# A change to a kernel

A Trainium2 kernel in raw Bass. Each change is traced through the code before it is run; then its result is given, and at the end why.

## The inputs

From the reference program:

~~~python
kernel_name = 'mk_conv_preact_d4_conv_nhwc128_r2_569a6b'
~~~

The reference program's inputs, by name, type and shape:

~~~text
x: float32 [1, 256, 256, 64]
L0_conv_mask: float32 [1, 256, 256]
L0_conv_norm_g: float32 [64]
L0_conv_norm_b: float32 [64]
L0_conv_Wl: float32 [64, 64]
L0_conv_Wr: float32 [64, 64]
L0_conv_Wlg: float32 [64, 64]
L0_conv_Wrg: float32 [64, 64]
L0_conv_Wog: float32 [64, 64]
L0_conv_out_norm_g: float32 [64]
L0_conv_out_norm_b: float32 [64]
L0_conv_Wout: float32 [64, 64]
L1_conv_mask: float32 [1, 256, 256]
L1_conv_norm_w: float32 [64]
L1_conv_norm_b: float32 [64]
L1_conv_w_left: float32 [64, 64]
L1_conv_w_right: float32 [64, 64]
L1_conv_w_lgate: float32 [64, 64]
L1_conv_w_rgate: float32 [64, 64]
L1_conv_w_ogate: float32 [64, 64]
L1_conv_onorm_w: float32 [64]
L1_conv_onorm_b: float32 [64]
L1_conv_w_out: float32 [64, 64]
L2_conv_Wa1: float32 [64, 16]
L2_conv_ba1: float32 [16]
L2_conv_Wa2: float32 [64, 16]
L2_conv_ba2: float32 [16]
L2_conv_Wb1: float32 [64, 16]
L2_conv_bb1: float32 [16]
L2_conv_Wb2: float32 [64, 16]
L2_conv_bb2: float32 [16]
L2_conv_ln2_g: float32 [16]
L2_conv_ln2_b: float32 [16]
L2_conv_Wg: float32 [64, 64]
L2_conv_bg: float32 [64]
L2_conv_Wz: float32 [16, 64]
L2_conv_bz: float32 [64]
L3_conv_ln_in_w: float32 [64]
L3_conv_ln_in_b: float32 [64]
L3_conv_Wga: float32 [64, 64]
L3_conv_bga: float32 [64]
L3_conv_Wla: float32 [64, 64]
L3_conv_bla: float32 [64]
L3_conv_Wgb: float32 [64, 64]
L3_conv_bgb: float32 [64]
L3_conv_Wlb: float32 [64, 64]
L3_conv_blb: float32 [64]
L3_conv_ln_o_w: float32 [64]
L3_conv_ln_o_b: float32 [64]
L3_conv_Wgo: float32 [64, 64]
L3_conv_bgo: float32 [64]
L3_conv_Wlo: float32 [64, 64]
L3_conv_blo: float32 [64]
~~~

## The kernel

This version passes the check below. Parts that the changes do not touch are left out, as marked.

~~~python
from contextlib import ExitStack
import numpy as np
import concourse.bass as bass
from concourse import mybir
F32 = mybir.dt.float32
BF16 = mybir.dt.bfloat16
F16 = mybir.dt.float16
ALU = mybir.AluOpType
ACT = mybir.ActivationFunctionType
LN_SET = "natural_log_exp_and_others"
AXIS = mybir.AxisListType
P = 128
S = 256
C = 64
HALF = S // 2
CH = 512
NCH = HALF * S // CH
ROWS = CH // S
SEG = 16
SCH = SEG // ROWS
BODY = 2 * SCH
BATCH = 8
R_PART, R_ONE = 32, 96
QUAD = 32
EPS = 1e-5
SHARED = 16384
# ... lines 27 to 30 left out
        self.sem, self.base = handle, base
# ... lines 32 to 35 left out
def build(nc, a, out):
    with ExitStack() as ctx:
        def sb(name, shape, dt=F32):
            return ctx.enter_context(nc.sbuf_tensor(name, shape, dt))
        def counter(name, base=FIRST):
            return Counter(ctx.enter_context(nc.semaphore(name)), base)
        k = {
            "basis": sb("basis", [P, P]), "var_w": sb("var_w", [P, 2 * BATCH - 2 + QUAD]), "ident": sb("ident", [P, P]),
            "pool_w": sb("pool_w", [P, P]), "last_row": sb("last_row", [2, P]), "unit": sb("unit", [P, 3]),
            "gn": sb("gn", [P, 12]), "gn_stats": sb("gn_stats", [P, NCH, 6]),
            "vec": sb("vec", [P, NVEC]), "center": sb("center", [P, P]), "shift": sb("shift", [P, 1]),
            "w_out": sb("w_out", [P, P]),
            "out_bias": sb("out_bias", [P, 1]), "one": sb("one", [1, P]),
            "mask": sb("mask", [P, 2, 2, P]),
        }
        k["gn_sums"] = k["gn_stats"][:].rearrange("p a b -> p (a b)")[:, 0:2 * NCH].rearrange("p (a n) -> p a n", a=2)
        ps = [ctx.enter_context(nc.psum_tensor(f"ps{n}", [P, 2, 512], F32)) for n in range(4)]
        c = {n: counter(n) for n in (
            "fold_vec", "fold_mm", "fold_act", "stat_done", "z_done", "sq_done", "var_done", "log_done", "r_done", "r_part", "r_split", "spread_done",
            "xn_done", "hi_done", "lo_done", "proj_done", "gate_mm_done", "sig_done", "gate_done", "masked", "lr_done", "pair_read",
            "tr_done", "tr_copied", "tri_done", "packed", "o_copied", "o_stored", "o_moved",
            "ln_stat", "ln_root", "ln_scale", "centered", "scaled", "act_scaled", "wt_done", "wt_copied", "gated",
            "out_mm_done", "u_cleared", "out_gated", "x_new", "counted", "aggregated")}
        for n, ring in (("const_in", 1), ("x_in", 8), ("lr_out", 2), ("first_out", 2), ("gate_out", 4), ("lr_in", 2),
                        ("xc_in", 4), ("gc_in", 4), ("x_out", 4), ("r_moved", 2)):
            for i in range(ring):
                c[f"{n}{i}"] = counter(f"{n}{i}", 16)
        start_counters(nc, c, k, a)
        first_statistics(nc, a, c, k)
        x = a["x"]
        for n, kind in enumerate(("masked", "masked_bf16", "plain", "normed")):
# ... lines 67 to 75 left out
def first_statistics(nc, a, c, k):
    x, lasting = a["x"], ("basis", "var_w", "ident", "pool_w", "last_row", "unit", "one")
    wide = 4 * CH
    turns = HALF * S // wide
    with ExitStack() as ctx:
        xin = ctx.enter_context(nc.sbuf_tensor("xin", [P, 4, wide], F32))
        block = ctx.enter_context(nc.Block())
        @block.sync
        def _(sp):
            with sp.Fori(0, turns // 4) as t:
                for s in range(4):
                    sp.wait_ge(c["stat_done"].sem, c["stat_done"](t * 4 + s - 3))
                    sp.dma_start(xin[:, s, :], x[:, bass.ds((t * 4 + s) * wide, wide)]).then_inc(c[f"xc_in{s}"].sem, 16)
# ... lines 89 to 92 left out
        def _(dve):
            with dve.Fori(0, turns // 4) as t:
                for s in range(4):
                    load = c[f"xc_in{s}"]
                    dve.wait_ge(load.sem, load(t * 16 + 16))
                    for q in range(4):
                        last = dve.bn_stats(k["gn_stats"][:, bass.ds(t * 16 + s * 4 + q, 1), :].rearrange("p a b -> p (a b)"),
                                            xin[:, s, q * CH:(q + 1) * CH])
                    last.then_inc(c["stat_done"].sem, 1)
    for s in range(4):
        c[f"xc_in{s}"].advance(16 * turns // 4)
    c["stat_done"].advance(turns)
    c["const_in0"].advance(16 * len(lasting))
def layer(nc, n, kind, a, x, x_new, c, k, ps):
    low, HG = (BF16, 16) if kind == "masked_bf16" else (F32, 8)
    with nc.sbuf_tensor(f"shared{n}", [P, SHARED], F32) as shared:
        blocks = shared[:].bitcast(low).rearrange(f"p ({'l n' if kind == 'plain' else 'n l'} b s e) -> p l n b s e", l=2, n=2, b=2, s=S // SEG)
        layer_stages(nc, n, kind, a, x, x_new, shared, blocks, c, k, ps)
def layer_stages(nc, n, kind, a, x, x_new, shared, blocks, c, k, ps):
    normed_in = kind != "plain"
    masked = kind in ("masked", "masked_bf16")
    low = BF16 if kind == "masked_bf16" else F32
    H = 16 if kind == "plain" else C
    HG = 16 if low == BF16 else 8
    left_right = a[f"left_right{n}"]
    with ExitStack() as outer:
# ... lines 119 to 143 left out
        with ExitStack() as ctx:
            O = ctx.enter_context(nc.sbuf_tensor(f"O{n}", [P, 2, HALF, 2, H], F32))
            triangle(nc, n, not masked, low, H, HG, left_right, blocks, O, c, k, ps)
            output(nc, n, masked, H, O, shared, kept, x, a["gate"], x_new, c, k, ps)
class Fold:
    def __init__(self, nc, ctx, n, kind, a, c, k, ps, scratch=None):
# ... lines 150 to 201 left out
    def multiply_bias(self, pe):
        k = self.k
        pe.wait_ge(self.loaded.sem, self.loaded(16 * len(self.loads)))
        if self.masked:
            for kb in range(2):
                for ib in range(2):
                    at = kb * S + ib * P
# ... lines 209 to 260 left out
    def normed_weights(self, dve, beside):
# ... lines 262 to 277 left out
        step(dve.tensor_reduce(k["size"][:, 2:3], folded[:, CH:640], AXIS.X, ALU.max, apply_absolute_value=True))
# ... lines 279 to 281 left out
        step(dve.tensor_scalar(k["size_diag"][:], k["ident"][0:3, 0:3], k["size_t"][:], None, ALU.mult))
# ... lines 283 to 285 left out
        for group, (lo, hi) in enumerate(((0, S), (S, CH), (CH, 640))):
            step(dve.tensor_scalar(folded[:, lo:hi], folded[:, lo:hi], k["inverse"][:, group:group + 1], None, ALU.mult))
        parts = folded[:, 0:CH].rearrange("p (a g e) -> p a g e", a=2, g=2)
        step(dve.tensor_tensor(k["w_both"][:], parts[:, :, 0, :], parts[:, :, 1, :], ALU.add))
        for w, halves in ((k["w_both"][:].rearrange("p a e -> p (a e)"), k["w_heads"]), (folded[:, CH:640], k["w_gate"])):
# ... lines 291 to 293 left out
    def scale_output(self, dve):
# ... lines 295 to 297 left out
        if not self.masked:
            dve.wait_ge(mm.sem, mm(self.mm_of["bias"]))
            step(dve, dve.tensor_tensor(k["out_bias"][:], self.P_BIAS, vec[:, V_OUT_B:V_OUT_B + 1], ALU.add))
            step(dve, dve.tensor_scalar(k["w_out"][:], k["w_out"][:], vec[:, V_ON_G:V_ON_G + 1], None, ALU.mult))
# ... lines 302 to 316 left out
def store_part(sp, left_right, stage, seg, part, done):
    lr, kb, g = part // 4, part // 2 % 2, part % 2
    groups = left_right[lr].rearrange("n k b s e -> k n b s e")
    src = stage[:, g, kb, lr, 1:, :]
    dst = groups[:, 1:, kb, bass.ds(seg + g * (S // SEG // 2), 1), :].rearrange("k n s e -> k n (s e)")
    sp.dma_start(dst, src).then_inc(done.sem, 16)
def last_stage(blocks, low, groups):
    second = blocks[:, 0, 1] if low == BF16 else blocks[:, :, 1].rearrange("p l b s e -> p (l b) s e")
    return second.rearrange("p b s e -> p (b s e)").rearrange("p (g b l n e) -> p g b l n e", g=2, b=2, l=2, n=groups)
def store_first(sp, blocks, stage, seg, lr, g, done):
    src = stage[:, g, :, lr, 0, :]
# ... lines 328 to 334 stand in the diff
        def sb(name, shape, dt=F32):
            return ctx.enter_context(nc.sbuf_tensor(f"{name}_{n}", shape, dt))
        xs, zs, sq = sb("xs", [P, 8, CH]), sb("zs", [P, 16, CH]), sb("sq", [P, 2, CH])
        log_var, r, r_rest = sb("log_var", [P, P]), sb("r", [P, P]), sb("r_rest", [P, P])
        terms = sb("terms", [P, 3, P], BF16)
        r_terms = sb("r_terms", [P, 2, CH], BF16)
        xn, hi, lo = sb("xn", [P, 2, CH]), sb("hi", [P, 4, CH], F16), sb("lo", [P, 4, CH], F16)
        sig, gates = sb("sig", [P, 4, CH]), sb("gates", [P, 4, CH])
        paired = low == BF16
        stage0 = sb("stage0", [P, 2, 2, 2, C // HG, SEG * HG], low)
        stage = [stage0[:], last_stage(blocks, low, C // HG)]
# ... lines 346 to 348 left out
        pair_read = c["pair_read"] if masked else c["lr_done"]
        scratch = {}
        if not paired:
            free = blocks[:, 0, 0].rearrange("p b s e -> p (b s e)")
            scratch = {"w_raw": free[:, 0:640], "w_scaled": free[:, 640:1280], "b_rows": free[0:2, 1280:1920]}
            if masked:
                scratch["mask_in"] = free[:, 1920:1920 + 2 * S].rearrange("p (b i) -> p b i", b=2)
        fold = Fold(nc, ctx, n, kind, a, c, {**k, "spread_in": xn[:].rearrange("p a b -> p (a b)")}, ps, scratch)
        block = ctx.enter_context(nc.Block())
        bodies = NCH // BODY
        def pair(row, a):
            return PAIR[row].rearrange("p g (b a e) -> p (g b) a e", b=2, a=2)[:, :, a, :]
        def staged(b, q, row):
            at = q % SCH * ROWS + row
            return stage[b].rearrange("p g b l n (h i) -> p (g b) (l n h) i", h=HG)[:, :, :, at]
        def bodies_of(eng, step):
            with eng.Fori(0, bodies - 1) as i:
                for q in range(BODY):
                    step(i, q, lambda lead: True)
            for q in range(BODY):
                step(bodies - 1, q, lambda lead: q + lead < BODY)
        @block.sync
        def _(sp):
            def load(i, q):
                m = i * BODY + q
                sp.wait_ge(c["z_done"].sem, c["z_done"](m - 6))
                sp.dma_start(xs[:, q % 8:q % 8 + 2, :].rearrange("p a b -> p (a b)"),
                             x[:, bass.ds(m * CH, 2 * CH)]).then_inc(c[f"x_in{q % 8 // 2}"].sem, 16)
            def store_gate(i, q):
                m = i * BODY + q
                sp.wait_ge(c["gate_done"].sem, c["gate_done"](m + 2))
                sp.dma_start(gate[:, bass.ds(m * CH, 2 * CH)],
                             gates[:, q % 4:q % 4 + 2, :].rearrange("p a b -> p (a b)")).then_inc(c[f"gate_out{q % 4 // 2}"].sem, 16)
            def store_parts(i, q):
                if q % SCH < SEG_PARTS // 2:
                    seg = q // SCH - 1
                    if q % SCH == 0:
                        sp.wait_ge(c["lr_done"].sem, c["lr_done"]((i * BODY + q) * 2))
                        for lr in range(2):
                            for g in range(2):
# ... lines 389 to 406 stand in the diff
                    store_parts(i, q)
                if q % 2 == 1:
                    store_gate(i, q - 1)
            load(0, 0)
# ... lines 411 to 417 stand in the diff
                for q in range(BODY):
                    step(i, q, lambda lead: i * BODY + q + lead < NCH)
            sp.wait_ge(c["lr_done"].sem, c["lr_done"](NCH * 2))
            for lr in range(2):
                for g in range(2):
                    store_first(sp, blocks, stage[1], S // SEG // 2 - 1, lr, g, c["first_out1"])
            for s in range(2):
                sp.wait_ge(c[f"gate_out{s}"].sem, c[f"gate_out{s}"](16 * NCH // 4))
# ... lines 426 to 429 left out
        def _(pe):
            def center(i, q, bank, readers):
# ... lines 432 to 434 left out
                pe.wait_ge(c["sq_done"].sem, c["sq_done"](readers))
                pe.matmul(bank, k["center"][:], xs[:, q % 8, :], start=True, stop=True).then_inc(c["z_done"].sem, 1)
            def variance(i, q):
                m = i * BODY + q
                at = q % BATCH
                pe.wait_ge(c["sq_done"].sem, c["sq_done"](m + 1))
                if at == 0:
                    pe.wait_ge(c["log_done"].sem, c["log_done"](i * (BODY // BATCH) + q // BATCH))
                first = 2 * (BATCH - 1 - at)
                for quad in range(CH // P):
                    last = pe.matmul(VAR[quad * QUAD:quad * QUAD + QUAD, :], k["var_w"][:, first:first + QUAD],
                                     sq[:, q % 2, quad * P:quad * P + P], start=(at == 0), stop=(at == BATCH - 1))
                last.then_inc(c["var_done"].sem, 1)
            def spread(i, q):
                m = i * BODY + q
                b = q // BATCH
                moved = c[f"r_moved{b % 2}"]
                pe.wait_ge(moved.sem, moved((i * (BODY // BATCH // 2) + b // 2 + 1) * MOVES * 16))
                pe.wait_ge(c["xn_done"].sem, c["xn_done"](m))
                pe.matmul(R, k["spread"][:, q % BATCH, :], r_terms[:, b % 2, :], start=True, stop=True).then_inc(c["spread_done"].sem, 1)
            def heads(i, q, row):
                m = i * BODY + q
                if row == 0:
                    pe.wait_ge(c["lo_done"].sem, c["lo_done"](m + 1))
                pe.wait_ge(pair_read.sem, pair_read(m * 2 + row - 1))
                for kb in range(2):
                    at = row * S + kb * P
                    for step, (tokens, part) in enumerate(((hi, 0), (lo, 0), (hi, 1))):
                        for g in range(2):
                            half = slice(g * C, g * C + C)
                            last = pe.matmul(PAIR[row][:, g, kb * S:kb * S + S], tokens[half, q % 4, at:at + P],
                                             k["w_heads"][half, part, :], start=(step == 0), stop=(step == 2))
# ... lines 467 to 473 left out
            def step(i, q, more):
                if more(NORM):
                    spread(i, q + NORM)
                if more(CENTER):
                    center(i, q + CENTER, Z, i * BODY + q + CENTER)
                if more(VARIANCE):
                    variance(i, q + VARIANCE)
# ... lines 481 to 487 left out
            for q in range(CENTER):
# ... lines 489 to 491 left out
                for part in between.get(q, ()):
                    part(pe)
                if q >= CENTER - NORM:
                    spread(0, q - (CENTER - NORM))
# ... lines 496 to 498 left out
        def _(act):
            def square(i, q, bank):
                m = i * BODY + q
                act.wait_ge(c["z_done"].sem, c["z_done"](m + 1))
                act.wait_ge(c["xn_done"].sem, c["xn_done"](m - 15))
                act.activation(zs[:, q % 16, :], bank, ACT.Identity, bias=k["shift"][:])
                act.wait_ge(c["var_done"].sem, c["var_done"](m - 1))
                act.activation(sq[:, q % 2, :], bank, ACT.Square, bias=k["shift"][:]).then_inc(c["sq_done"].sem, 1)
            def root(i, b):
                batch = i * (BODY // BATCH) + b
                act.preload_act_table_set(LN_SET)
                act.wait_ge(c["var_done"].sem, c["var_done"](batch * BATCH + BATCH))
                act.activation(log_var[:], VAR, ACT.Ln, bias=k["unit"][:, 2:3]).then_inc(c["log_done"].sem, 1)
                act.wait_ge(c["log_done"].sem, c["log_done"](batch + 1))
                act.wait_ge(c["r_split"].sem, c["r_split"](batch))
                act.activation(r[:], log_var[:], ACT.Exp, scale=-0.5).then_inc(c["r_done"].sem, 1)
            def gate_pair(i, q, row):
                m = i * BODY + q
                slot = (2 * q + row) % 4
                act.wait_ge(c["proj_done"].sem, c["proj_done"](m * 2 + row + 1))
                act.wait_ge(c["lr_done"].sem, c["lr_done"](m * 2 + row - 3))
                act.activation(sig[:, slot, :].rearrange("p (c e) -> p c e", c=4), pair(row, 0),
                               ACT.Sigmoid, scale=k["largest"][:, 0:1]).then_inc(c["sig_done"].sem, 1)
            def step(i, q, more):
# ... lines 523 to 532 stand in the diff
                act.activation(gates[:, q % 4, :], GATE, ACT.Sigmoid, scale=k["largest"][:, 2:3]).then_inc(c["gate_done"].sem, 1)
            fold.root(act)
            act.wait_ge(fold.done.sem, fold.done(8))
            for q in range(CENTER):
                square(0, q, AHEAD_Z[q % 2])
                if q == BATCH:
                    root(0, 0)
            step(0, 0, lambda lead: True)
            with act.Fori(0, bodies - 2) as i:
                for q in range(1, 1 + BODY):
                    step(i, q, lambda lead: True)
            for q in range(1, 2 * BODY):
                step(bodies - 2, q, lambda lead: q + lead < 2 * BODY)
        @block.vector
        def _(dve):
            parts = c["r_part"]
            def split_high(i, b):
                batch = i * (BODY // BATCH) + b
                moved = c[f"r_moved{(b - 1) % 2}"]
                dve.wait_ge(moved.sem, moved((i * (BODY // BATCH // 2) + (b - 1) // 2 + 1) * MOVES * 16))
                dve.wait_ge(c["r_done"].sem, c["r_done"](batch + 1))
                dve.tensor_copy(terms[:, 0, :], r[:]).then_inc(parts.sem, 1)
                dve.wait_ge(parts.sem, parts(batch * R_PARTS + 1))
                dve.tensor_tensor(r_rest[:], r[:], terms[:, 0, :], ALU.subtract).then_inc(parts.sem, 1)
            def split_low(i, b):
                batch = i * (BODY // BATCH) + b
                dve.wait_ge(parts.sem, parts(batch * R_PARTS + 2))
                dve.tensor_copy(terms[:, 1, :], r_rest[:]).then_inc(parts.sem, 1)
                dve.wait_ge(parts.sem, parts(batch * R_PARTS + 3))
                dve.tensor_tensor(terms[:, 2, :], r_rest[:], terms[:, 1, :], ALU.subtract).then_inc(c["r_split"].sem, 1)
            def clear_r_terms():
                dve.memset(r_terms[:], 0.0).then_inc(c["r_part"].sem, 1)
                dve.wait_ge(c["r_part"].sem, c["r_part"](1))
                dve.memset(r_terms[R_ONE:R_ONE + 1, :, :], 1.0).then_inc(c["r_part"].sem, 1)
                c["r_part"].advance(2)
            def norm(i, q):
                m = i * BODY + q
                dve.wait_ge(c["spread_done"].sem, c["spread_done"](m + 1))
                dve.wait_ge(c["lo_done"].sem, c["lo_done"](m - 1))
                if masked:
                    dve.wait_ge(c["gate_mm_done"].sem, c["gate_mm_done"](m - 3))
                    dve.tensor_tensor(hi[:, q % 4, :], zs[:, q % 16, :], R, ALU.mult).then_inc(c["hi_done"].sem, 1)
                dve.tensor_tensor(xn[:, q % 2, :], zs[:, q % 16, :], R, ALU.mult).then_inc(c["xn_done"].sem, 1)
# ... lines 576 to 579 left out
            def left_and_right(i, q):
# ... lines 581 to 585 left out
                for row in range(ROWS):
                    factor = sig[:, (2 * q + row) % 4, :].rearrange("p (c e) -> p c e", c=4)
                    dst = factor if masked else staged(b, q, row)
                    dve.wait_ge(c["sig_done"].sem, c["sig_done"](m * 2 + row + 1))
                    dve.scalar_tensor_tensor(dst, pair(row, 1),
                                             k["largest"][:, 1:2], factor, ALU.mult, ALU.mult).then_inc(pair_read.sem, 1)
            def step(i, q, more):
                if more(NORM):
                    norm(i, q + NORM)
                for split, lead in zip((split_high, split_low), SPLIT):
                    if more(lead) and (q + lead) % BATCH == 0:
                        split(i, (q + lead) // BATCH)
# ... lines 598 to 604 left out
            for q in range(NORM):
# ... lines 606 to 608 left out
        def _(pool):
            def mask_pair(i, q, row):
                m = i * BODY + q
                b = q // SCH
                if q % SCH == 0 and row == 0:
                    pool.wait_ge(c[f"lr_out{b}"].sem, c[f"lr_out{b}"](i * 16 * SEG_PARTS))
                    pool.wait_ge(c[f"first_out{b}"].sem, c[f"first_out{b}"](i * 64))
                pool.wait_ge(c["pair_read"].sem, c["pair_read"](m * 2 + row + 1))
                product = sig[:, (2 * q + row) % 4, :].rearrange("p (a e) -> p a e", a=4)
                by_g = k["mask"][:].rearrange("p g b i -> p (g b) i")
                mk = by_g[:, :, bass.ds(m * ROWS + row, 1)].to_broadcast([P, 4, P])
                pool.tensor_tensor(staged(b, q, row), product, mk,
                                   ALU.mult).then_inc(c["lr_done"].sem, 1)
            def mask_rows(i, q):
                m = i * BODY + q
                b = q // SCH
                if q % SCH == 0:
                    pool.wait_ge(c[f"lr_out{b}"].sem, c[f"lr_out{b}"](i * 16 * SEG_PARTS))
# ... lines 627 to 637 stand in the diff
                pool.wait_ge(c["hi_done"].sem, c["hi_done"](m + 1))
                pool.tensor_tensor(lo[:, q % 4, :], xn[:, q % 2, :], hi[:, q % 4, :], ALU.subtract).then_inc(c["lo_done"].sem, 1)
            def step(i, q, more):
                if more(NORM):
                    low_part(i, q + NORM)
                if paired:
                    mask_rows(i, q)
                elif masked:
                    for row in range(ROWS):
                        mask_pair(i, q, row)
            for q in range(NORM):
                low_part(0, q)
            bodies_of(pool, step)
    fold.finish()
    for s in range(4):
        c[f"x_in{s}"].advance(16 * NCH // 8)
    for s in range(2):
        c[f"gate_out{s}"].advance(16 * NCH // 4)
        c[f"lr_out{s}"].advance(16 * SEG_PARTS * (bodies - s))
        c[f"first_out{s}"].advance(64 * bodies)
    batches = NCH // BATCH
    for name in ("log_done", "r_done", "r_split"):
        c[name].advance(batches)
    c["r_part"].advance(R_PARTS * batches)
    for s in range(2):
        c[f"r_moved{s}"].advance(16 * MOVES * batches // 2)
    for name in ("z_done", "sq_done", "var_done", "spread_done", "xn_done", "hi_done", "lo_done", "gate_mm_done", "gate_done"):
        c[name].advance(NCH)
    for name in ("proj_done", "sig_done", "lr_done") + (("pair_read",) if masked else ()):
        c[name].advance(2 * NCH)
def project_plain(nc, n, HG, x, gate, kept, blocks, c, k, ps):
    with ExitStack() as ctx:
        def sb(name, shape, dt=F32):
            return ctx.enter_context(nc.sbuf_tensor(f"{name}_{n}", shape, dt))
        xs, xn = sb("xs", [P, 8, CH]), sb("xn", [P, 4, CH])
        biased, product, gates = sb("biased", [P, 2, 4, P]), sb("product", [P, 2, 4, C]), sb("gates", [P, 4, CH])
        TILES, GATE = [ps[0][:, q, :] for q in range(2)], [ps[1][:, q, :] for q in range(2)]
        block = ctx.enter_context(nc.Block())
        bodies = NCH // BODY
        @block.sync
        def _(sp):
            def load(i, q):
                m = i * BODY + q
                sp.wait_ge(c["xn_done"].sem, c["xn_done"](m - 7))
                sp.dma_start(xs[:, q % 8, :], x[:, bass.ds(m * CH, CH)]).then_inc(c[f"x_in{q % 8}"].sem, 16)
            def store(i, q):
                m = i * BODY + q
                sp.wait_ge(c["gate_done"].sem, c["gate_done"](m + 1))
                sp.dma_start(gate[:, bass.ds(m * CH, CH)], gates[:, q // 2 % 4, :]).then_inc(c[f"gate_out{q // 2 % 4}"].sem, 16)
# ... lines 687 to 701 left out
        def _(pe):
            with pe.Fori(0, bodies) as i:
                for q in range(BODY):
# ... lines 705 to 712 left out
                    pe.matmul(GATE[q % 2], k["w_proj"][:, CH:CH + P], xn[:, q % 4, :],
                              start=True, stop=True).then_inc(c["gate_mm_done"].sem, 1)
        @block.vector
        def _(dve):
            def affine(i, q):
# ... lines 718 to 721 left out
                dve.tensor_scalar(xn[:, q % 4, :], xs[:, q % 8, :], k["gn"][:, 6:7], k["gn"][:, 7:8],
                                  ALU.mult, ALU.add).then_inc(c["xn_done"].sem, 1)
            def multiply(i, q):
# ... lines 725 to 730 left out
                dve.wait_ge(c["lr_done"].sem, c["lr_done"](m - 1))
                dve.tensor_tensor(product[:, q % 2], biased[:, q % 2, :, 0:C], biased[:, q % 2, :, C:P],
                                  ALU.mult).then_inc(c["sig_done"].sem, 1)
# ... lines 734 to 744 left out
        def _(act):
            with act.Fori(0, bodies) as i:
                for q in range(BODY):
# ... lines 748 to 750 left out
                    for row in range(ROWS):
                        at = q % SCH * ROWS + row
                        segs = blocks[:].rearrange("p l n b (g s) (h i) -> p s (b g) (l n) h i", g=2, h=HG)[:, bass.ds(i * 2 + b, 1)]
                        dst = segs[:, :, :, :, :, at].rearrange("p a g m h -> p (a g) m h")
                        src = product[:, q % 2, 2 * row:2 * row + 2, :].rearrange("p b (g n h) -> p (b g) n h", g=2, h=HG)
                        last = act.activation(dst, src, ACT.Sigmoid)
                    last.then_inc(c["lr_done"].sem, 1)
# ... lines 758 to 762 left out
                    else:
                        dst = kept[:, bass.ds(i * (BODY // 2) + q // 2, 1), :].rearrange("p a b -> p (a b)")
# ... lines 765 to 767 left out
        c[f"x_in{s}"].advance(16 * NCH // 8)
    for s in range(4):
        c[f"gate_out{s}"].advance(16 * NCH // 8)
    for name in ("xn_done", "proj_done", "masked", "sig_done", "lr_done", "gate_mm_done", "gate_done"):
        c[name].advance(NCH)
def triangle(nc, n, turned, low, H, HG, left_right, blocks, O, c, k, ps):
    turns = H // HG // 2
    rounded_first = low == BF16
    RING = 2 if turned else 4
# ... lines 777 to 788 stand in the diff
            return rounded[:, slot].rearrange("p (b g i) -> p b g i", b=2, g=2)
        def o_of(ch):
            return O[:].rearrange("p b i g h -> p b g i h")[:, :, :, :, bass.ds(ch, 1)].rearrange("p b g i h -> p b g (i h)")
        def loaded(t, s):
            return c[f"lr_in{s}"](t * 32 + 32 * s)
        if not stays:
            @block.sync
            def _(sp):
                def load(t, s):
                    sp.wait_ge(c["tri_done"].sem, c["tri_done"](channel(t, s, 0) - HG))
                    for lr, dst in ((0, left), (1, right)):
                        sp.dma_start(dst[:, s].rearrange("p b s e -> p (b s e)"),
                                     left_right[lr, bass.ds(t * 2 + s, 1)].rearrange("n k b s e -> k (n b s e)")
                                     ).then_inc(c[f"lr_in{s}"].sem, 16)
                for part in range(SEG_PARTS):
                    store_part(sp, left_right, last_stage(blocks, low, C // HG), S // SEG // 2 - 1, part, c["lr_out1"])
# ... lines 805 to 810 left out
        def _(pe):
            def turn(t, s, h):
                ch = channel(t, s, h)
                pe.wait_ge(c["packed"].sem, c["packed"](ch + 1))
                pe.wait_ge(c["tr_copied"].sem, c["tr_copied"](ch - 1))
                for kb in range(2):
                    for jb in range(2):
                        at = kb * S + jb * P
                        last = pe.transpose(ps[2 + h % 2][:, 0, at:at + P],
                                            packed[:, h % RING, jb, kb * P:kb * P + P], k["ident"][:])
                last.then_inc(c["tr_done"].sem, 1)
            def contract(t, s, h):
# ... lines 823 to 834 stand in the diff
                                         moving, start=(kb == 0), stop=(kb == 1))
                last.then_inc(c["tri_done"].sem, 1)
            with pe.Fori(0, turns) as t:
                for s in range(2):
                    if not stays:
                        pe.wait_ge(c[f"lr_in{s}"].sem, loaded(t, s))
                    if turned:
                        turn(t, s, 0)
                    for h in range(HG):
                        if turned and h + 1 < HG:
# ... lines 845 to 847 left out
        def _(dve):
            def pack(t, s, h):
                ch = channel(t, s, h)
                if h == 0 and not stays:
                    dve.wait_ge(c[f"lr_in{s}"].sem, loaded(t, s))
                free = c["tr_done"] if turned else c["tri_done"]
                dve.wait_ge(free.sem, free(ch + 1 - RING))
                dve.tensor_copy(packed[:, h % RING].rearrange("p b (s i) -> p b s i", i=SEG),
                                rows_of(right, s, h)).then_inc(c["packed"].sem, 1)
            def turned_copy(t, s, h):
                ch = channel(t, s, h)
                dve.wait_ge(c["tr_done"].sem, c["tr_done"](ch + 1))
                dve.wait_ge(c["tri_done"].sem, c["tri_done"](ch - 1))
                dve.tensor_copy(right_t[:, h % 2].rearrange("p b j -> p (b j)"),
                                ps[2 + h % 2][:, 0, :]).then_inc(c["tr_copied"].sem, 1)
            def spread_out(ch):
# ... lines 864 to 874 stand in the diff
                        if turned:
                            pack(t, s, 0)
                        for h in range(HG):
                            if not turned:
                                pack(t, s, h)
                            else:
                                if h + 1 < HG:
                                    pack(t, s, h + 1)
                                turned_copy(t, s, h)
        if rounded_first:
            @block.gpsimd
            def _(pool):
                with pool.Fori(0, turns) as t:
                    for s in range(2):
                        for h in range(0, HG, 2):
                            ch = channel(t, s, h)
                            pool.wait_ge(c["o_copied"].sem, c["o_copied"](ch + 1))
                            pool.tensor_copy(o_of(ch), rounded_of(h % 4)).then_inc(c["o_moved"].sem, 1)
        @block.scalar
        def _(act):
            with act.Fori(0, turns) as t:
                for s in range(2):
                    for h in range(HG):
                        ch = channel(t, s, h)
                        act.wait_ge(c["tri_done"].sem, c["tri_done"](ch + 1))
                        if rounded_first:
                            spread = c["o_stored"] if h % 2 else c["o_moved"]
                            act.wait_ge(spread.sem, spread(t * HG + (s * HG + h) // 2 - 1))
                            act.activation(rounded[:, h % 4], ps[h % 4 // 2][:, h % 2, :], ACT.Copy).then_inc(c["o_copied"].sem, 1)
                        else:
                            act.activation(o_of(ch), ps[h % 4 // 2][:, h % 2, :].rearrange("p (b g i) -> p b g i", b=2, g=2),
                                           ACT.Copy).then_inc(c["o_copied"].sem, 1)
    if not stays:
# ... lines 908 to 914 stand in the diff
def output(nc, n, gate_first, H, O, shared, kept, x, gate, x_new, c, k, ps):
    counted = n < 3
    HH = 2 * H
    BATCHES = 2 if gate_first else 4
    BATCH = BODY // BATCHES
    TOK = 2 * ROWS * BATCH
    STAT, CENTER, SCALE, TURN, GATED, OUTMM, OUTGATED = BATCH + 6, 5, 4, 3, 2, 1 if gate_first else 2, 1
    LOAD_X, LOAD_G = 4, 6 if gate_first else 5
    EVERY = 2 if kept is not None else 1
    RING = 4
    shares_scale = n == 3
    with ExitStack() as ctx:
        def sb(name, shape, dt=F32):
            return ctx.enter_context(nc.sbuf_tensor(f"out_{name}_{n}", shape, dt))
        rings = [shared[:, at * RING * CH:(at + 1) * RING * CH].rearrange("p (r e) -> p r e", r=RING) for at in range(6)]
        xs, gs, xo, u, scaled, either = rings
        scaled = scaled[:, :, 0:8 * H].rearrange("p r (b t h) -> p r b t h", b=2, h=H)
        centered, og = (either.rearrange("p r (b t h) -> p r b t h", b=2, h=H), None) if gate_first else (None, either)
# ... lines 933 to 935 left out
        block = ctx.enter_context(nc.Block())
        bodies = NCH // BODY
        rows = O[:].rearrange("p b i g h -> p b (i g) h")
# ... lines 939 to 943 left out
        def per_token(values, q):
            at = q % BATCH * 2 * ROWS
            return values[:, q // BATCH % BATCHES, :, at:at + 2 * ROWS, :].to_broadcast([P, 2, 2 * ROWS, H])
# ... lines 947 to 952 left out
        def bodies_of(eng, step):
            with eng.Fori(0, bodies - 1) as i:
                for q in range(BODY):
                    step(i, q, lambda lead: True)
            for q in range(BODY):
                step(bodies - 1, q, lambda lead: q + lead < BODY)
        @block.sync
        def _(sp):
            def load_x(i, q):
# ... lines 962 to 964 left out
                sp.dma_start(xs[:, q % RING, :], x[:, bass.ds(m * CH, CH)]).then_inc(c[f"xc_in{q % RING}"].sem, 16)
            def load_g(i, q):
# ... lines 967 to 971 left out
                slot = q // EVERY % RING
                sp.dma_start(gs[:, slot, :], gate[:, bass.ds(m * CH, CH)]).then_inc(c[f"gc_in{slot}"].sem, 16)
            def step(i, q, more):
# ... lines 975 to 980 left out
                sp.dma_start(x_new[:, bass.ds(m * CH, CH)], xo[:, q % RING, :]).then_inc(c[f"x_out{q % RING}"].sem, 16)
# ... lines 982 to 990 left out
        def _(dve):
            def statistics(i, q):
# ... lines 993 to 996 left out
                for jb in range(2):
                    for row in range(ROWS):
                        at = (q % BATCH * ROWS + row) * 2
# ... lines 1000 to 1002 left out
            def invert(i, b):
                batch = i * BATCHES + b
                dve.wait_ge(c["ln_root"].sem, c["ln_root"](batch + 1))
# ... lines 1006 to 1010 left out
                dve.wait_ge(c["ln_scale"].sem, c["ln_scale"](batch + 1))
            def gate_input(i, q):
# ... lines 1013 to 1017 left out
                dve.tensor_tensor(u[:, q % RING], TURNED[q % 4], gs[:, q % RING, :], ALU.mult).then_inc(c["gated"].sem, 1)
            def gate_output(i, q):
# ... lines 1020 to 1033 left out
                dve.scalar_tensor_tensor(og[:, q % RING], OUT[q % 4], k["out_bias"][:], gates,
                                         ALU.add, ALU.mult, accum_out=sums).then_inc(c["out_gated"].sem, 1)
            def aggregate():
# ... lines 1037 to 1042 left out
                if gate_first:
                    dve.tensor_scalar(mean, sums[:, 0:1], 1.0 / (NCH * CH), None, ALU.mult).then_inc(done.sem, 1)
                    dve.wait_ge(done.sem, done(2))
                    dve.tensor_tensor(off, mean, old_mean, ALU.subtract).then_inc(done.sem, 1)
                else:
                    dve.tensor_scalar(off, sums[:, 0:1], 1.0 / (NCH * CH), None, ALU.mult).then_inc(done.sem, 1)
# ... lines 1049 to 1051 left out
                dve.tensor_tensor(off, off, off, ALU.mult).then_inc(done.sem, 1)
                dve.wait_ge(done.sem, done(4))
                dve.scalar_tensor_tensor(var, sums[:, 1:2], 1.0 / (NCH * CH), off, ALU.mult, ALU.subtract).then_inc(done.sem, 1)
# ... lines 1055 to 1084 left out
        def _(pool):
# ... lines 1086 to 1091 left out
            def scale(i, q):
                m = i * BODY + q
                if q % BATCH == 0:
                    batch = i * BATCHES + q // BATCH
                    pool.wait_ge(c["ln_scale"].sem, c["ln_scale"](batch + 1))
# ... lines 1097 to 1102 left out
                pool.tensor_tensor(scaled[:, q % RING], tokens, per_token(rs[:].unsqueeze(4), q),
                                   ALU.mult).then_inc(c["scaled"].sem, 1)
# ... lines 1105 to 1134 left out
        def _(pe):
            def turn(i, q):
# ... lines 1137 to 1143 left out
                for row in range(ROWS):
                    for jb in range(2):
                        at = row * S + jb * P
# ... lines 1147 to 1174 left out
        def _(act):
# ... lines 1176 to 1185 left out
            def scale(i, q):
# ... lines 1187 to 1189 left out
                for jb in range(2):
                    for token in range(2 * ROWS):
                        tokens = rows[:, jb, bass.ds(m * 2 * ROWS + token, 1), :].rearrange("p t h -> p (t h)")
                        at = q % BATCH * 2 * ROWS + token
# ... lines 1194 to 1196 left out
            def root(i, b):
                batch = i * BATCHES + b
                act.wait_ge(c["ln_stat"].sem, c["ln_stat"](batch * BATCH + BATCH))
                act.wait_ge(c["ln_scale"].sem, c["ln_scale"](batch - BATCHES + 1))
# ... lines 1201 to 1203 left out
            def step(i, q, more):
# ... lines 1205 to 1208 left out
                if gate_first:
# ... lines 1210 to 1213 left out
                    act.activation(xo[:, q % RING, :], OUT[q % 4], ACT.Copy,
                                   accum_out=k["gn_sums"][:, 0, bass.ds(m, 1)]).then_inc(c["x_new"].sem, 1)
                    act.activation(OUT[q % 4], OUT[q % 4], ACT.Square, scale=-1.0, bias=k["gn"][:, 0:1],
                                   accum_out=k["gn_sums"][:, 1, bass.ds(m, 1)]).then_inc(c["counted"].sem, 1)
                elif counted:
                    m = i * BODY + q
                    act.wait_ge(c["x_new"].sem, c["x_new"](m + 1))
                    act.activation(og[:, q % RING], xo[:, q % RING, :], ACT.Square, scale=-1.0, bias=k["gn"][:, 0:1],
                                   accum_out=k["gn_sums"][:, 1, bass.ds(m, 1)]).then_inc(c["counted"].sem, 1)
# ... lines 1223 to 1271 left out
    for n, H in ((2, 16), (3, C)):
# ... lines 1273 to 1285 left out
def layouts(inputs):
# ... lines 1287 to 1297 left out
    def add(n, gates, projections, out_gate, w_out, vec, gate_bias=None, proj_bias=None, out_gate_bias=None):
        w = [twice(np.concatenate(part, axis=1)) for part in (gates, projections)] + [twice(out_gate)]
        arrays[f"w_proj{n}"] = np.concatenate(w, axis=1)
        rows = np.zeros((2, 640), np.float32)
# ... lines 1302 to 1318 left out
    for half, parts in enumerate((("Wa1", "Wb1"), ("Wa2", "Wb2"))):
# ... lines 1320 to 1322 left out
    rows = np.zeros((2, 640), np.float32)
# ... lines 1324 to 1354 left out
~~~

## The check

Each version is built for the chip and then run in the instruction-level simulator with its race detector on. The run must end, and the outputs must be finite and agree with the reference within bounds. A version can fail by a data race, a semaphore race, a deadlock, NaN or inf, wrong values, a read of memory that it has not written, or a refusal by the build. The simulator fills memory that was never written with NaN and refuses most reads of bytes that still belong to an earlier tile.

## Change 1, to the kernel above

~~~diff
--- before.py
+++ after.py
@@ -328,7 +328,7 @@
     dst = blocks[:, lr, 0, :, bass.ds(seg + g * (S // SEG // 2), 1), :].rearrange("p b s e -> p b (s e)")
     sp.dma_start(dst, src).then_inc(done.sem, 16)
 def project(nc, n, kind, low, HG, x, a, left_right, blocks, c, k, ps):
-    LOAD, CENTER, VARIANCE, SPLIT, MOVE, NORM = 18, 14, 13, (5, 4), 3, 2
+    LOAD, CENTER, VARIANCE, SPLIT, MOVE, NORM = 20, 16, 15, (7, 6), (6, 5), 2
     R_PARTS, MOVES = 3, 3 * CH // P
     masked, gate = kind != "normed", a["gate"]
     with ExitStack() as ctx:
@@ -389,18 +389,23 @@
                                 store_first(sp, blocks, stage[seg % 2], i * 2 + seg, lr, g, c[f"first_out{seg % 2}"])
                     for part in (q % SCH * 2, q % SCH * 2 + 1):
                         store_part(sp, left_right, stage[seg % 2], i * 2 + seg, part, c[f"lr_out{seg % 2}"])
-            def move_r(i, b):
+            def move_high(i, b):
                 batch = i * (BODY // BATCH) + b
-                moved = c[f"r_moved{b % 2}"]
-                sp.wait_ge(c["r_split"].sem, c["r_split"](batch + 1))
+                sp.wait_ge(c["r_part"].sem, c["r_part"](batch * R_PARTS + 1))
                 sp.wait_ge(c["spread_done"].sem, c["spread_done"](batch * BATCH - BATCH))
-                for term in range(3):
-                    for quad in range(CH // P):
-                        sp.dma_start(r_terms[R_PART * term:R_PART * term + 2 * BATCH, b % 2, quad * P:quad * P + P],
-                                     terms[quad * QUAD:quad * QUAD + 2 * BATCH, term, :]).then_inc(moved.sem, 16)
+                move(0, b)
+            def move_low(i, b):
+                sp.wait_ge(c["r_split"].sem, c["r_split"](i * (BODY // BATCH) + b + 1))
+                move(1, b)
+                move(2, b)
+            def move(term, b):
+                for quad in range(CH // P):
+                    sp.dma_start(r_terms[R_PART * term:R_PART * term + 2 * BATCH, b % 2, quad * P:quad * P + P],
+                                 terms[quad * QUAD:quad * QUAD + 2 * BATCH, term, :]).then_inc(c[f"r_moved{b % 2}"].sem, 16)
             def step(i, q, more, first=False):
-                if more(MOVE) and (q + MOVE) % BATCH == 0:
-                    move_r(i, (q + MOVE) // BATCH)
+                for part, lead in zip((move_high, move_low), MOVE):
+                    if more(lead) and (q + lead) % BATCH == 0:
+                        part(i, (q + lead) // BATCH)
                 if q % 2 == 0 and more(LOAD):
                     load(i, q + LOAD)
                 if not (first and q < SCH):
@@ -411,7 +416,8 @@
             fold.load(sp)
             for q in range(2, LOAD, 2):
                 load(0, q)
-            move_r(0, 0)
+            move_high(0, 0)
+            move_low(0, 0)
             for q in range(BODY):
                 step(0, q, lambda lead: True, first=True)
             for i in range(1, bodies):
@@ -523,10 +529,10 @@
                 m = i * BODY + q
                 if more(CENTER):
                     square(i, q + CENTER, Z)
+                gate_pair(i, q, 0)
+                gate_pair(i, q, 1)
                 if more(VARIANCE) and (q + VARIANCE) % BATCH == BATCH - 1:
                     root(i, (q + VARIANCE) // BATCH)
-                gate_pair(i, q, 0)
-                gate_pair(i, q, 1)
                 act.wait_ge(c["gate_mm_done"].sem, c["gate_mm_done"](m + 1))
                 stored = c[f"gate_out{q % 4 // 2}"]
                 act.wait_ge(stored.sem, stored(i * 64 + q // 4 * 16))
@@ -627,11 +633,16 @@
                     pool.wait_ge(c[f"first_out{b}"].sem, c[f"first_out{b}"](i * 64))
                 pool.wait_ge(c["pair_read"].sem, c["pair_read"](m * 2 + 2))
                 slot, at = 2 * q % 4, q % SCH * ROWS
-                product = sig[:, slot:slot + 2, :].rearrange("p r (c e) -> p c e r", c=4)
+                product = sig[:, slot:slot + 2, :].rearrange("p r (c l n h) -> p l c n h r", c=4, l=2, h=HG)
                 by_g = k["mask"][:].rearrange("p g b i -> p (g b) i")
-                mk = by_g[:, :, bass.ds(m * ROWS, ROWS)].unsqueeze(2).to_broadcast([P, 4, P, ROWS])
-                rows = stage[b].rearrange("p g b l n (h i) -> p (g b) (l n h) i", h=HG)[:, :, :, at:at + ROWS]
-                pool.tensor_tensor(rows, product, mk, ALU.mult).then_inc(c["lr_done"].sem, 2)
+                mk = by_g[:, :, bass.ds(m * ROWS, ROWS)].unsqueeze(2)
+                left = stage[b][:, :, :, 0].rearrange("p g b n (h i) -> p (g b) (n h) i", h=HG)[:, :, :, at:at + ROWS]
+                pool.tensor_tensor(left, product[:, 0].rearrange("p c n h r -> p c (n h) r"),
+                                   mk.to_broadcast([P, 4, P // 2, ROWS]), ALU.mult)
+                for row in range(ROWS):
+                    right = stage[b][:, :, :, 1].rearrange("p g b n (i h) -> p (g b) n i h", h=HG)[:, :, :, at + row]
+                    pool.tensor_tensor(right, product[:, 1, :, :, :, row],
+                                       mk[:, :, :, row:row + 1].to_broadcast([P, 4, P // 2 // HG, HG]), ALU.mult).then_inc(c["lr_done"].sem, 1)
             def low_part(i, q):
                 m = i * BODY + q
                 pool.wait_ge(c["xn_done"].sem, c["xn_done"](m + 1))
@@ -777,12 +788,14 @@
     with ExitStack() as ctx:
         left, right = blocks[:, 0], blocks[:, 1]
         stays = turns == 1
-        packed = ctx.enter_context(nc.sbuf_tensor(f"packed{n}", [P, RING, 2, S], low))
+        packed = None if rounded_first else ctx.enter_context(nc.sbuf_tensor(f"packed{n}", [P, RING, 2, S], low))
         rounded = ctx.enter_context(nc.sbuf_tensor(f"rounded{n}", [P, 4, 2 * S], BF16)) if rounded_first else None
         right_t = ctx.enter_context(nc.sbuf_tensor(f"right_t{n}", [P, 2, 2, S], F32)) if turned else None
         block = ctx.enter_context(nc.Block())
         def channel(t, s, h):
             return t * (2 * HG) + (s * HG + h)
+        def right_of(s, h):
+            return right[:, s].rearrange("p b s (i h) -> p b (s i) h", h=HG)[:, :, :, h]
         def rows_of(block, s, h):
             return block[:, s].rearrange("p b s (h i) -> p b s h i", h=HG)[:, :, :, h, :]
         def rounded_of(slot):
@@ -823,12 +836,13 @@
                 ch = channel(t, s, h)
                 if turned:
                     pe.wait_ge(c["tr_copied"].sem, c["tr_copied"](ch + 1))
-                else:
+                elif not rounded_first:
                     pe.wait_ge(c["packed"].sem, c["packed"](ch + 1))
                 pe.wait_ge(c["o_copied"].sem, c["o_copied"](ch - 3))
                 for jb in range(2):
                     for kb in range(2):
                         stationary = (right_t[:, h % 2, kb, jb * P:jb * P + P] if turned
+                                      else right_of(s, h)[:, kb, jb * P:jb * P + P] if rounded_first
                                       else packed[:, h % RING, kb, jb * P:jb * P + P])
                         moving = rows_of(left, s, h)[:, kb]
                         last = pe.matmul(ps[h % 4 // 2][:, h % 2, jb * S:jb * S + S], stationary,
@@ -864,11 +878,8 @@
                 dve.wait_ge(c["o_copied"].sem, c["o_copied"](ch + 1))
                 dve.tensor_copy(o_of(ch), rounded_of(ch % 4)).then_inc(c["o_stored"].sem, 1)
             if rounded_first:
-                for ch in range(H):
-                    pack(ch // (2 * HG), ch // HG % 2, ch % HG)
-                    if ch >= 2 and ch % 2 == 1:
-                        spread_out(ch - 2)
-                spread_out(H - 1)
+                for ch in range(1, H, 2):
+                    spread_out(ch)
             else:
                 with dve.Fori(0, turns) as t:
                     for s in range(2):
@@ -908,7 +919,7 @@
         c["lr_out1"].advance(16 * SEG_PARTS)
         for s in range(2):
             c[f"lr_in{s}"].advance(32 * (turns - 1 + s))
-    for name in ("packed", "tri_done", "o_copied") + (("tr_done", "tr_copied") if turned else ()):
+    for name in ("tri_done", "o_copied") + (() if rounded_first else ("packed",)) + (("tr_done", "tr_copied") if turned else ()):
         c[name].advance(H)
     for name in ("o_stored", "o_moved") if rounded_first else ():
         c[name].advance(H // 2)
~~~

### Trace

1. Hunks in order.
 - Leads: LOAD 18→20, CENTER 14→16, VARIANCE 13→15, SPLIT (5,4)→(7,6), MOVE 3→(6,5). Touches `xs`, `zs`, `sq`, VAR and their counters.
 - `move_r` splits into `move_high` (waits `r_part`, `spread_done`) and `move_low` (waits `r_split`). Both read `terms`, write `r_terms` and raise `r_moved`.
 - SP prologue calls both for batch 0.
 - ACT `step`: `root` moves behind the two `gate_pair` calls.
 - `mask_rows`: one product becomes a left one and two right ones, the right half now stored "(i h)"; `lr_done` rises 1+1.
 - `triangle`: `packed` vanishes for bf16 and `right_of` is added.
 - `contract` drops the `packed` wait for bf16.
 - The DVE bf16 loop keeps only `spread_out`.
 - `packed` leaves the bf16 advance list.

2. Constants: ROWS = 512/256 = 2, SCH = 8, BODY = 16, BATCH = 8, NCH = 64, bodies = 4, MOVES = 12.

3. Does LOAD = 20 overwrite a live `xs` slot? `load` of m writes slots m%8 and the next, last held by chunks m-8 and m-7. It waits `z_done(m - 6)`, so chunks through m-7 are centred. For m = 20 that is 14 centres. The prologue's last load, m = 18, waits for 12, and PE centres 16 chunks before its steps. The wait closes it.

4. Does CENTER = 16 exceed the 16-slot `zs` ring? ACT step 0 squares chunk 16 into slot 0 after `xn_done(m - 15)` = 1, so chunk 0 is normalised. DVE normalises chunk 0 in its prologue (NORM = 2), and in the masked layers `hi` of that chunk precedes its `xn_done` increment on the FIFO queue. The ring is exactly enough.

5. Can variance and root deadlock? ACT `root` fires at (q+15)%8 == 7, so q = 0 gives batch 1, after `gate_pair(0, 0, ...)`. It needs `var_done(16)`, and variance 15 is PE step 0. PE step 1 does variance 16, which waits `log_done(2)`, supplied by ACT step 0. ACT step 0 needs heads of chunk 0, which need only prologue work on DVE and Pool. The printed waits form no cycle; the centre and variance lines of the PE prologue are left out.

6. Splits: DVE step 1 does `split_high` of batch 1 (1+7 = 8), and step 2 does `split_low`. SP moves high at q = 2 and low at q = 3. `spread` of chunk 8 is PE step 6. `split_high` of batch 1 waits `r_moved0` at 192, all twelve moves of batch 0, so reuse of `terms` is guarded. The schedule is coherent.

7. Does the new wait in `move_high` name the right number? It is `sp.wait_ge(c["r_part"].sem, c["r_part"](batch * R_PARTS + 1))`. Per batch `r_part` rises three times: the copy to `terms[:, 0]`, the subtract, and the copy to `terms[:, 1]`. R_PARTS = 3 matches. There are two further increments in `clear_r_terms`, which then calls `c["r_part"].advance(2)`.

8. Who sees that advance? It is a Python call inside the `@block.vector` body. The `@block.sync` body stands earlier and forms its wait values as it is traced, so with base B it waits for B + 3·batch + 1. DVE, after the advance, uses B + 2: its copy of `terms[:, 0]` brings the semaphore to B + 2 + 3·batch + 1. Formerly only DVE read `r_part`, so the mid-body shift harmed nothing. Lines 27 to 30, lines 32 to 35 and the call to `clear_r_terms` are left out, but `advance` after each stage shows a base changed at trace time, and DVE's own later values need the shift.

9. Batch 0 with B = 0: SP waits for 1, which the first `dve.memset(r_terms[:], 0.0)` supplies. The copy needed is increment 3. Batch 1: SP waits for 4, while the semaphore stands at 5 once batch 0 is split; the copy is increment 6. Batch 7: SP waits for 22, while 23 is reached after batch 6 and the copy is 24. Every `move_high` wait is two short.

10. Does another SP wait close it? For batch 1, `move_high` sits at SP step 2, after `store_gate` of step 1, which waits `gate_done(2)`. ACT's gate 1 needs heads of chunk 1, whose waits reach `pair_read(2)`: DVE step 0. The copy is in DVE step 1, behind `norm` of chunk 3. ACT's root of batch 1 precedes gate 1, so `r` is written, but nothing carries the DVE copy to SP. `spread_done(batch * BATCH - BATCH)` is 0 there and concerns readers of `r_terms`.

11. For batch 0, `load(0, 18)` waits `z_done(12)`. The printed chain reaches `log_done(1)` through variance 8, so Ln and perhaps Exp lie before it, but not the DVE copy. The DMA reads `terms[:, 0, :]` with no edge to `tensor_copy(terms[:, 0, :], r[:])`. `move_low` is sound: `r_split` has no mid-body advance, and `move_low` moves terms 1 and 2 only.

12. Remaining: `mask_rows`. P = 128 splits as l 2, n 4, h 16. The right destination `[P, 4, 4, 16]` matches `product[:, 1, :, :, :, row]` and the mask broadcast. The left product carries no increment, but each core takes later Pool instructions only after its share of it, and the row-0 completion joins all eight cores. The total stays two per chunk.

13. `right_of`: s steps 256 elements and i steps 16, so (s i) merges to 256 entries of step 16, the layout Pool wrote. SBUF bf16 is a legal stationary operand. PE itself waits `lr_in` per t and s, and loads wait `tri_done(channel - HG)`, so the deleted `packed` wait loses nothing.

14. `spread_out(ch)` for odd ch still waits `o_copied(ch + 1)`, and H/2 increments match `o_stored`. Neither `packed` increments nor its advance remain for bf16.

15. Ranking: the off-by-two wait is present on every schedule, from the first masked layer. SP's DMA read of `terms[:, 0, :]` is unordered with DVE's write, so a race report is the forecast; stale or unwritten values would only be consequences. The one escape would be a counter that behaves otherwise in its unprinted lines.

Verdict before the run: it fails with a data race (chance of passing: 7 in 100).

### Result

The version failed with a data race.

~~~text
RaceCondition: Single-core race (core 0)
READ(terms_0) without proper synchronization with prior op WRITE(terms_0) which is DVE instruction #98, but this READ is only synchronized with DVE instructions through #86. The current op is SDMA packets on HWDGE queue of SP (qSPDynamicHW) engines 0,1,2,3,4,5,6,7,8,9,10,11,12,13,14,15 (#39 on engine 0).
Prior Instruction I-3417 : DVE TensorCopy wait:S[r_done]>=17 out=[dt.bfloat16@terms_0_set:[[384, 128], [1, 128]]] in=[dt.float32@r_0_set:[[128, 128], [1, 128]]]  update:S[r_part]++1
Current Instruction I-402 :  SP DMACopy wait:S[spread_done]>=8 out=[dt.bfloat16@r_terms_0_set:[[1024, 16], [1, 128]]] in=[dt.bfloat16@terms_0_set:[[384, 16], [1, 128]]] queue=qSPDynamicHW mode=Copy oob_is_err=True cce_op=AluOpType.bypass single_packet=False ant_dge_precooked=False  update:S[r_moved0]+=16
~~~

## Trying a fix

Steps 7 to 9 found this. The message ties it to batch 0: DVE #98, waiting `r_done` at 17, writes `terms_0`, while SP's DMA, waiting `spread_done` at 8, has DVE only through #86. SP's `r_part` wait needs the two increments of `clear_r_terms` added.

~~~diff
--- before.py
+++ after.py
@@ -392,5 +392,5 @@
             def move_high(i, b):
                 batch = i * (BODY // BATCH) + b
-                sp.wait_ge(c["r_part"].sem, c["r_part"](batch * R_PARTS + 1))
+                sp.wait_ge(c["r_part"].sem, c["r_part"](batch * R_PARTS + 3))
                 sp.wait_ge(c["spread_done"].sem, c["spread_done"](batch * BATCH - BATCH))
                 move(0, b)
~~~

SP now waits for B + 3·batch + 3, the increment of the copy to `terms[:, 0, :]`, and that count also covers both memsets of `r_terms`. The copy of batch 1 stands in DVE step 1 and needs nothing from SP after its step 2, so no cycle is seen. The remaining risk is a second fault hidden behind this one, in the longer leads, the split mask product or the bf16 triangle. Chance of passing: 87 in 100.

The patched version passed the check.

The pass confirms that waiting for B + 3·batch + 3 closes the reported race; the patched version was not run on a chip. It cures the fault without extra order: the move of term 0 still need not wait for `r_split`, so nothing of the change is given up. The try rests on lines that are left out, those of `Counter` and the call to `clear_r_terms`; the message and the pass agree with its reading of them. The literal 3 now depends on the two increments in `clear_r_terms` and on SP being traced before `c["r_part"].advance(2)`, so a change to either needs a change to the literal. The other hunks passed together, and none is proven alone.

## Why change 1 failed

The printed calls and the two runs fit this rule: an `advance` inside a body changes only wait values formed later in the trace, while the semaphore itself counts every increment. The earlier kernel was safe because `move_r` waited for `r_split`, which has no mid-body advance; in the printed lines only DVE waited on `r_part`. A chip would be exposed too: engines are unsynchronized except through semaphores, so the DMA may fetch stale `terms`; not run there.

The trace in hindsight. Steps 7 to 9 decided it, and their counts hold for each batch they work out. Step 9 counts from a base of 0; the message's 17 for `r_done` and 8 for `spread_done` both fit batch 0 with a base of 16, and the shortfall of two does not depend on the base. The race bears out step 11's missing edge and settles step 8's doubt about whether the advance shifts SP: had SP's wait included those two increments, it would have covered the copy. Step 11's chain to `log_done(1)` and step 5's prologue rested on left-out lines; the pass of the patched version supports the remaining hunks, which it keeps, without settling them for a chip.

To carry over. When a second engine starts waiting on a counter, list every increment of that semaphore and check where its Python-side `advance` is traced relative to each body that forms wait values.
